# Edge-list one-hot construction rebuilt in whole chunks of five columns with fp16 tensor operands, and an earlier schedule for the first direction's list

A Trainium2 kernel in raw Bass, reviewed for correctness before it was run.

## The reference

~~~python
import numpy as np
import jax
import jax.numpy as jnp
def _softmax(x, axis=-1):
    return jax.nn.softmax(x, axis=axis)
def _gelu(x):
    return jax.nn.gelu(x, approximate=True)
def _silu(x):
    return jax.nn.silu(x)
def _sigmoid(x):
    return jax.nn.sigmoid(x)
def _layernorm(x, axis=-1, eps=1e-05):
    m = jnp.mean(x, axis=axis, keepdims=True)
    v = jnp.var(x, axis=axis, keepdims=True)
    return (x - m) / jnp.sqrt(v + eps)
def _scatter_add(tgt, idx, src, axis=0):
    return tgt.at[idx].add(src)
def _segment_sum(src, seg, n):
    return jax.ops.segment_sum(src, seg, n)
kernel_name = 'mk_gnn_ffn_d1_gnn_r32_d85fd0'
def setup_inputs(seed: int=0):
    np.random.seed(seed)
    _w = jnp.asarray
    def _rec_inputs():
        import jax
        import jax.numpy as jnp
        _gk = jax.random.key(seed)
        x = -6.415e-05 + 1 * jax.random.normal(jax.random.fold_in(_gk, 1), (625, 512), jnp.float32)
        _s = jax.random.randint(jax.random.fold_in(_gk, 2), (5000,), 0, 625, jnp.int32)
        _d = jax.random.randint(jax.random.fold_in(_gk, 3), (5000,), 0, 625, jnp.int32)
        _loop = jnp.arange(625, dtype=jnp.int32)
        src = jnp.concatenate([_s, _d, _loop])
        dst = jnp.concatenate([_d, _s, _loop])
        _o = jnp.argsort(dst, stable=True)
        src = src[_o]
        dst = dst[_o]
        edge_type_8 = jax.random.randint(jax.random.fold_in(_gk, 12), (10625,), 0, 8, jnp.int32)
        return (x, src, dst, edge_type_8)
    x, src, dst, edge_type_8 = _rec_inputs()
    def _L0_gnn_setup():
        import jax, jax.numpy as jnp
        import numpy as np
        N = 625
        E = 5000
        D = 512
        R = 8
        key = jax.random.key(seed)
        ks = jax.random.split(key, 8)
        inp = {'input': jax.random.normal(ks[0], (N, D), dtype=jnp.float32), 'heads': jax.random.randint(ks[1], (E,), 0, N), 'tails': jax.random.randint(ks[2], (E,), 0, N), 'rel': jax.random.randint(ks[3], (E,), 0, R), 'W_self': jax.random.normal(ks[4], (D, D), dtype=jnp.float32) * 0.03, 'b_self': jnp.zeros((D,), dtype=jnp.float32), 'W_rel': jax.random.normal(ks[5], (2 * R, D, D), dtype=jnp.float32) * 0.03, 'b_rel': jnp.zeros((2 * R, D), dtype=jnp.float32)}
        return inp
    _L0_gnn_all = _L0_gnn_setup()
    _L0_gnn_in = {k: v for k, v in _L0_gnn_all.items() if k in ('W_self', 'b_self', 'W_rel', 'b_rel')}
    del _L0_gnn_all
    def _L0_ffn_setup():
        import jax, jax.numpy as jnp
        import numpy as np
        B, S, H, E, F, TOP_K = (4, 64, 512, 16, 1024, 2)
        def _moe_forward(inputs, router_w, gate_w, up_w, down_w):
            b, s, h = inputs.shape
            x = inputs.reshape(-1, h)
            T = x.shape[0]
            router_logits = x @ router_w.T
            top_vals, top_idx = jax.lax.top_k(router_logits, TOP_K)
            weights = jax.nn.softmax(top_vals.astype(jnp.float32), axis=-1)
            combine = jnp.zeros((T, router_w.shape[0]), jnp.float32)
            combine = combine.at[jnp.arange(T)[:, None], top_idx].set(weights)
            def step(acc, ew):
                wg, wu, wd, ce = ew
                hid = jax.nn.silu(x @ wg) * (x @ wu)
                y = hid @ wd
                return (acc + ce[:, None] * y, None)
            out0 = jnp.zeros_like(x)
            out, _ = jax.lax.scan(step, out0, (gate_w, up_w, down_w, combine.T))
            return (out.reshape(b, s, h), router_logits, top_idx)
        key = jax.random.key(seed)
        k0, k1, k2, k3, k4 = jax.random.split(key, 5)
        scale = 0.02
        return {'inputs': jax.random.normal(k0, (B, S, H), dtype=jnp.float32), 'router_w': jax.random.normal(k1, (E, H), dtype=jnp.float32) * scale, 'gate_w': jax.random.normal(k2, (E, H, F), dtype=jnp.float32) * scale, 'up_w': jax.random.normal(k3, (E, H, F), dtype=jnp.float32) * scale, 'down_w': jax.random.normal(k4, (E, F, H), dtype=jnp.float32) * scale}
    _L0_ffn_all = _L0_ffn_setup()
    _L0_ffn_in = {k: v for k, v in _L0_ffn_all.items() if k in ('router_w', 'gate_w', 'up_w', 'down_w')}
    del _L0_ffn_all
    return {'x': x, 'src': src, 'dst': dst, 'edge_type_8': edge_type_8, 'L0_gnn_W_self': _L0_gnn_in['W_self'], 'L0_gnn_b_self': _L0_gnn_in['b_self'], 'L0_gnn_W_rel': _L0_gnn_in['W_rel'], 'L0_gnn_b_rel': _L0_gnn_in['b_rel'], 'L0_ffn_router_w': _L0_ffn_in['router_w'], 'L0_ffn_gate_w': _L0_ffn_in['gate_w'], 'L0_ffn_up_w': _L0_ffn_in['up_w'], 'L0_ffn_down_w': _L0_ffn_in['down_w']}
def reference(x, src, dst, edge_type_8, L0_gnn_W_self, L0_gnn_b_self, L0_gnn_W_rel, L0_gnn_b_rel, L0_ffn_router_w, L0_ffn_gate_w, L0_ffn_up_w, L0_ffn_down_w):
    import jax
    import jax.numpy as jnp
    def _L0_gnn_ref(input, heads, tails, rel, W_self, b_self, W_rel, b_rel):
        import jax, jax.numpy as jnp
        import numpy as np
        N = 625
        E = 5000
        D = 512
        R = 8
        h_self = input @ W_self.T + b_self
        H_all = jnp.einsum('rod,nd->rno', W_rel, input) + b_rel[:, None, :]
        msg_to_heads = H_all[rel, tails]
        msg_to_tails = H_all[rel + R, heads]
        agg = jax.ops.segment_sum(msg_to_heads, heads, num_segments=N) + jax.ops.segment_sum(msg_to_tails, tails, num_segments=N)
        return jax.nn.relu(h_self + agg)
    def _L0_ffn_ref(inputs, router_w, gate_w, up_w, down_w):
        import jax, jax.numpy as jnp
        import numpy as np
        B, S, H, E, F, TOP_K = (4, 64, 512, 16, 1024, 2)
        def _moe_forward(inputs, router_w, gate_w, up_w, down_w):
            b, s, h = inputs.shape
            x = inputs.reshape(-1, h)
            T = x.shape[0]
            router_logits = x @ router_w.T
            top_vals, top_idx = jax.lax.top_k(router_logits, TOP_K)
            weights = jax.nn.softmax(top_vals.astype(jnp.float32), axis=-1)
            combine = jnp.zeros((T, router_w.shape[0]), jnp.float32)
            combine = combine.at[jnp.arange(T)[:, None], top_idx].set(weights)
            def step(acc, ew):
                wg, wu, wd, ce = ew
                hid = jax.nn.silu(x @ wg) * (x @ wu)
                y = hid @ wd
                return (acc + ce[:, None] * y, None)
            out0 = jnp.zeros_like(x)
            out, _ = jax.lax.scan(step, out0, (gate_w, up_w, down_w, combine.T))
            return (out.reshape(b, s, h), router_logits, top_idx)
        out, router_logits, selected_experts = _moe_forward(inputs, router_w, gate_w, up_w, down_w)
        return out
    x = x + _L0_gnn_ref(_layernorm(x, axis=-1), src, dst, edge_type_8, L0_gnn_W_self, L0_gnn_b_self, L0_gnn_W_rel, L0_gnn_b_rel)
    x = x + _L0_ffn_ref(_layernorm(x, axis=-1)[None], L0_ffn_router_w, L0_ffn_gate_w, L0_ffn_up_w, L0_ffn_down_w)[0]
    return x
_drawn_inputs = setup_inputs
def setup_inputs(seed=0):
    import zlib
    import numpy as np
    out = dict(_drawn_inputs(seed))
    spreads = {'L0_gnn_b_self': (0.0, 0.334), 'L0_gnn_b_rel': (0.0, 0.1)}
    factors = {'L0_ffn_router_w': 3.696,
     'L0_ffn_gate_w': 3.525,
     'L0_ffn_up_w': 3.447,
     'L0_ffn_down_w': 3.456}
    for name, (base, spread) in spreads.items():
        noise = np.random.default_rng([zlib.crc32(name.encode()), seed]).standard_normal(out[name].shape)
        drawn = base * np.exp(spread * noise) if base else spread * noise
        out[name] = jnp.asarray(drawn.astype(out[name].dtype))
    for name, factor in factors.items():
        out[name] = (out[name] * factor).astype(out[name].dtype)
    return out
~~~

## The kernel before

This version passed the check below.

Parts that the change does not touch are left out, as marked.

~~~python
from contextlib import ExitStack
import concourse.bass as bass
from concourse import mybir
F32 = mybir.dt.float32
F32R = mybir.dt.float32r
F16 = mybir.dt.float16
I32 = mybir.dt.int32
U32 = mybir.dt.uint32
ALU = mybir.AluOpType
ACT = mybir.ActivationFunctionType
AX = mybir.AxisListType
P = 128
N, D = 625, 512
TP, T = 125, 5
KC = D // P
R = 8
E = 10625
EP, EC = 125, 85
ROUND = 3.0 * 2 ** 22
SPANS = ((0, 0, 4, 9), (0, 4, 8, 9), (1, 0, 3, 7), (1, 3, 5, 5), (1, 5, 7, 5), (1, 7, 8, 3))
NTH = [n - [s[0] for s in SPANS].index(d) for n, (d, _, _, _) in enumerate(SPANS)]
BLOCKS = sum(T * c for _, _, _, c in SPANS)
IN_DIR = [sum(T * c for d, _, _, c in SPANS if d == way) for way in range(2)]
BUCKETS = T * len(SPANS)
ROUNDS = -(-E // (P * min(c for _, _, _, c in SPANS)))
PRODUCTS = 2 * R * T
HOT, HOT_SETS = 5, 3
LISTS = ((1, 5.5), (18, 2.5))
LAG, START, PACE = 3, 17, 3.0
LOW, BIASES = 32, 2 * R
WEIGHTS = 2 * R + 1
BIG = 2.0 ** 14
ROWS, PARTS, HOTS, OUTS = 10, 5, 10, 4
assert BLOCKS % ROWS == 0 and E < BIG
NX, F = 16, 1024
SLOTS = T * P
FC = F // P
MAXOV = (2 * N - NX) // P
TILES = NX + MAXOV
LISTED = TILES + 1
FIXED = 1
AHEAD = 8
GROUPS = NX + FIXED
MAIN = 112
LN_EPS = 1e-5
def build(nc, x, src, dst, edge_type, w_self, b_self, w_rel, b_rel, router_w, gate_w, up_w, down_w, out):
    ctx = ExitStack()
    with ctx:
        def sb(name, shape, dt, c=ctx):
            return c.enter_context(nc.sbuf_tensor(name, shape, dt))
        def ps(name, shape, dt, c):
            return c.enter_context(nc.psum_tensor(name, shape, dt))
        def sem(name):
            return ctx.enter_context(nc.semaphore(name))
        h_dram = nc.dram_tensor("h_dram", [1 + 2 * R * N, D], F32).ap()
        token_dram = nc.dram_tensor("token_dram", [N + 1, D + NX], F32).ap()
# ... lines 57 to 65 left out
        stage_gate = sb("stage_gate", [P, KC, F], F32)
        before = sb("before", [TP, TP], F16)
        ones16 = sb("ones16", [TP, TP], F16)
        slot_iota = sb("slot_iota", [TP, P], F16)
# ... lines 70 to 119 left out
        with ExitStack() as g:
            x_sb = sb("x_sb", [TP, T, D], F32, g)
            xt_hi = sb("xt_hi", [P, KC, N], F32R, g)
            xt_lo = sb("xt_lo", [P, KC, N], F32R, g)
            w_nat = sb("w_nat", [P, 2, KC, D], F32, g)
            wt_hi_sb = sb("wt_hi_sb", [P, 2, KC, D], F32R, g)
            wt_lo_sb = sb("wt_lo_sb", [P, 2, KC, D], F32R, g)
            carry = sb("carry", [TP, T, D], F32, g)
            first = sb("first", [P, 1], F32, g)
            bias_parts = sb("bias_parts", [P, D], F32R, g)
            select = sb("select", [P, BIASES], F32R, g)
            router_t = sb("router_t", [P, KC, NX], F32, g)
            block_iota = sb("block_iota", [EP, max(IN_DIR)], F16, g)
            seg_iota = sb("seg_iota", [P, TP], F32, g)
            place_in = sb("place_in", [EP, 2, EC], F32, g)
            held = sb("held", [EP, 2, EC], F32, g)
            first_block = sb("first_block", [EP, 2, EC], F32, g)
            told0 = sb("told0", [EP, 2, EC], F16, g)
            told1 = sb("told1", [EP, 2, EC], F32, g)
            n_rounds = sb("n_rounds", [1, 1], I32, g)
            def w_load(sp, j, signal):
                w = w_rel[j] if j < 2 * R else w_self
                sp.dma_start(w_nat[:, j % 2], w.rearrange("(c p) o -> p c o", p=P)).then_inc(signal, 16)
            with ExitStack() as f:
                iota_i = sb("iota_i", [P, P], I32, f)
                e_seg = sb("e_seg", [EP, 2, EC], I32, f)
                e_type = sb("e_type", [EP, EC], I32, f)
                e_tile = sb("e_tile", [EP, 2, EC], F32, f)
                e_in = sb("e_in", [EP, 2, EC], F32, f)
                e_first = sb("e_first", [EP, 2, EC], F32, f)
                e_rel = sb("e_rel", [EP, EC], F32, f)
                e_past = sb("e_past", [EP, len(SPANS), EC], F32, f)
                bucket = sb("bucket", [EP, 2, EC], F32, f)
                big16 = sb("big16", [EP, EP], F16, f)
                shift = sb("shift", [TP, T], F32, f)
                bucket_iota = sb("bucket_iota", [EP, BUCKETS], F32, f)
                bucket_hot = sb("bucket_hot", [EP, BUCKETS, EC], F16, f)
                rank_part = sb("rank_part", [EP, EC], F32, f)
                totals = sb("totals", [EC, BUCKETS], F16, f)
                crow = sb("crow", [1, BUCKETS], F32, f)
                per_block = sb("per_block", [1, 2, BUCKETS], F32, f)
# ... lines 161 to 168 left out
                PARTS_OF = ((0, 0, 2), (1, 2, 5), (1, 5, 6))
                def token_columns(a, t):
                    return a[:, :, t * TP:(t + 1) * TP]
                def turned(t):
                    return p_t[:, t % 2, 0:KC * TP].rearrange("p (c n) -> p c n", c=KC)
                block = f.enter_context(nc.Block())
                @block.sync
                def _(sp):
                    sp.dma_start(e_seg[:, 0], src.rearrange("(p c) -> p c", p=EP)).then_inc(edge_loaded, 16)
                    sp.dma_start(e_seg[:, 1], dst.rearrange("(p c) -> p c", p=EP)).then_inc(edge_loaded, 16)
                    sp.dma_start(e_type[:], edge_type.rearrange("(p c) -> p c", p=EP)).then_inc(edge_loaded, 16)
                    rows = x.rearrange("(t p) d -> p t d", p=TP)
                    sp.dma_start(x_sb[0:MAIN], rows[0:MAIN]).then_inc(x_loaded, 16)
                    sp.dma_start(x_sb[MAIN:TP], rows[MAIN:TP]).then_inc(x_loaded, 16)
                    sp.wait_ge(edge_consts, 1)
                    for row in (0, LOW):
                        sp.dma_start(bias_f[row:row + BIASES], b_rel).then_inc(bias_loaded, 16)
                    w_load(sp, 0, first_w_loaded)
                    for t in range(T):
                        sp.dma_start(carry[:, t], b_self.rearrange("(a d) -> a d", a=1).to_broadcast([TP, D])).then_inc(carry_loaded, 16)
                    sp.dma_start(router_t[:], router_w.rearrange("(c p) e -> p c e", p=P)).then_inc(small_loaded, 16)
                    sp.wait_ge(route_consts, 1)
# ... lines 191 to 201 left out
                def _(pool):
                    q = nc.gpsimd
                    q.memset(bias_f[:], 0.0).then_inc(edge_consts, 1)
                    q.iota(iota_i[:], [[1, P]], base=0, channel_multiplier=0).then_inc(consts_ready, 1)
                    q.memset(ones[:], 1.0).then_inc(consts_ready, 1)
                    pool.wait_ge(consts_ready, 2)
                    q.tensor_copy(bucket_iota[:], iota_i[0:EP, 0:BUCKETS]).then_inc(edge_consts, 1)
                    q.affine_select(out=ident[:], in_=ones[:], compare_op=ALU.is_equal, fill=0.0, base=0,
                                    pattern=[[-1, P]], channel_multiplier=1).then_inc(consts_ready, 1)
                    q.affine_select(out=before[:], in_=ones[0:TP, 0:TP], compare_op=ALU.is_gt, fill=0.0, base=0,
# ... lines 212 to 215 left out
                    q.tensor_scalar(big16[:], ident[0:EP, 0:EP], BIG, None, ALU.mult).then_inc(consts_ready, 1)
                    for n, (d, low, _, c) in enumerate(SPANS):
                        if low == 0:
                            q.memset(held[:, d], float(c * P))
                            i = q.memset(first_block[:, d], 0.0)
                    i.then_inc(edge_consts, 1)
                    q.memset(first[:], 1.0)
                    q.memset(zero_rows[:], 0.0).then_inc(route_consts, 1)
                    for n, (_, _, _, c) in enumerate(SPANS):
                        q.memset(per_block[:, 0, n * T:(n + 1) * T], 1 / (c * P))
                        i = q.memset(per_block[:, 1, n * T:(n + 1) * T], (c * P + 1) / 2 / (c * P))
                    i.then_inc(edge_consts, 1)
                    q.tensor_copy(block_iota[:], iota_i[0:EP, 1:1 + max(IN_DIR)])
                    q.tensor_copy(seg_iota[:], iota_i[:, 1:1 + TP])
                    q.iota(token_id_i[:], [[TP, T]], base=1, channel_multiplier=1)
                    link("pool", pool, q.iota(spare_row_i[:], [[0, 1]], base=N + 1, channel_multiplier=1))
                    q.tensor_copy(token_id[:], token_id_i[:])
                    q.tensor_copy(spare_row[:], spare_row_i[:])
                    q.tensor_copy(expert_iota[:], iota_i[0:TP, 0:NX])
                    q.tensor_copy(slot_iota[:], iota_i[0:TP, 0:P])
                    q.tensor_copy(tile_iota[:], iota_i[0:1, 0:LISTED])
                @block.vector
                def _(dve):
                    v = nc.vector
                    dve.wait_ge(edge_loaded, 48)
                    link("dve", dve, v.tensor_scalar(e_tile[:], e_seg[:], (TP - 1) / 2, 1 / TP, ALU.subtract, ALU.mult))
                    link("dve", dve, v.tensor_scalar(e_tile[:], e_tile[:], ROUND, None, ALU.add))
                    v.tensor_scalar(e_tile[:], e_tile[:], ROUND, None, ALU.subtract)
                    for n, (d, low, _, c) in enumerate(SPANS):
                        if low:
                            i = v.tensor_scalar(e_past[:, n], e_type[:], float(low), None, ALU.is_ge)
                    link("dve", dve, i)
                    for d in range(2):
                        i = v.tensor_copy(bucket[:, d], e_tile[:, d])
                    link("dve", dve, i)
                    for k in range(1, len(SPANS)):
                        steps_of = [n for n, s in enumerate(SPANS) if s[1] and NTH[n] == k]
                        for n in steps_of:
                            d = SPANS[n][0]
                            i = v.scalar_tensor_tensor(bucket[:, d], e_past[:, n], float(T), bucket[:, d], ALU.mult, ALU.add)
                        if steps_of:
                            link("dve", dve, i)
                    dve.wait_ge(edge_consts, 2)
                    for d in range(2):
                        of_dir = [n for n, s in enumerate(SPANS) if s[0] == d]
                        n_b = T * len(of_dir)
                        v.tensor_tensor(bucket_hot[:, T * of_dir[0]:T * of_dir[0] + n_b], bucket[:, d].unsqueeze(1).to_broadcast([EP, n_b, EC]),
                                        bucket_iota[:, 0:n_b].unsqueeze(2).to_broadcast([EP, n_b, EC]), ALU.is_equal).then_inc(hot_ready, 1)
                    def blocks_and_told():
                        dve.wait_ge(edge_consts, 3)
                        v.tensor_scalar(e_rel[:], e_type[:], float(P), None, ALU.mult)
                        i = v.scalar_tensor_tensor(e_in[:], e_tile[:], -float(TP), e_seg[:], ALU.mult, ALU.add)
                        for k in range(1, len(SPANS)):
                            steps_of = [n for n, s in enumerate(SPANS) if s[1] and NTH[n] == k]
                            for n in steps_of:
                                d, _, _, c = SPANS[n]
                                i = v.scalar_tensor_tensor(first_block[:, d], e_past[:, n], float(T * SPANS[n - 1][3]), first_block[:, d], ALU.mult, ALU.add)
                                if c != SPANS[n - 1][3]:
                                    i = v.scalar_tensor_tensor(held[:, d], e_past[:, n], float(P * (c - SPANS[n - 1][3])), held[:, d], ALU.mult, ALU.add)
                            if steps_of:
                                link("dve", dve, i)
                        for d in range(2):
                            told = (told0, told1)[d]
                            v.tensor_scalar(told[:, 0], e_seg[:, 1 - d], 1.0, None, ALU.add)
                            v.scalar_tensor_tensor(told[:, 1], e_in[:, d], float(1 + P * R * d), e_rel[:], ALU.add, ALU.add)
                        link("dve", dve, v.tensor_tensor(e_first[:], e_tile[:], held[:], ALU.mult))
                        v.scalar_tensor_tensor(first_block[:], e_first[:], 1 / P, first_block[:], ALU.mult, ALU.add)
                    def normal(t):
                        link("dve", dve, v.bn_stats(stats[:, t], x_sb[:, t]))
                        link("dve", dve, v.bn_aggr(meanvar[:, t], stats[:, t]))
                        v.tensor_scalar(rstd[:, t:t + 1], meanvar[:, t, 1:2], LN_EPS, None, ALU.add).then_inc(var_ready, 1)
                    def scales(t):
                        dve.wait_ge(root_ready, t + 1)
                        link("dve", dve, v.reciprocal(rstd[:, t:t + 1], rstd[:, t:t + 1]))
                        v.tensor_scalar(shift[:, t:t + 1], meanvar[:, t, 0:1], -1.0, rstd[:, t:t + 1],
                                        ALU.mult, ALU.mult).then_inc(scale_ready, 1)
                    def low_columns(t):
# ... lines 293 to 295 left out
                    def ranks(k):
                        d, n, past = PARTS_OF[k]
                        dve.wait_ge(ranks_full, k + 1)
                        into = rank_part[:] if k == 2 else place_in[:, d]
                        v.tensor_reduce(into, p_ranks[0:EP, 0:past - n, 0:T * EC].rearrange("p n (b c) -> p c n b", b=T),
                                        AX.XY, ALU.max).then_inc(ranks_taken, 1)
                    dve.wait_ge(x_loaded, 32)
                    normal(0)
# ... lines 304 to 354 left out
                def _(pe):
# ... lines 356 to 368 left out
                    def ranks(k):
# ... lines 370 to 372 left out
                        for s in range(n, past):
# ... lines 374 to 376 left out
                            for b in range(T):
                                i = m.matmul(p_ranks[0:EP, s - n, b * EC:(b + 1) * EC],
                                             totals[:, T * s + b:T * s + b + 1].to_broadcast([EC, EP]), before[0:EC, 0:EC],
                                             start=False, stop=(b == T - 1))
                        i.then_inc(ranks_full, 1)
                    pe.wait_ge(totals_ready, 1)
                    m.matmul(p_counts, ones16[0:EC, 0:1], totals[:], start=True, stop=True).then_inc(counts_full, 1)
                    turn(0)
                    ranks(0)
                    for t in range(1, T):
                        turn(t)
                    ranks(1)
                    ranks(2)
            with ExitStack() as f:
                temp = sb("temp", [EP, 2, 2, EC], F32, f)
                lane = sb("lane", [EP, 2, EC], F32, f)
                block_at = sb("block_at", [EP, 2, EC], F32, f)
                lane_hot = sb("lane_hot", [EP, HOT_SETS, HOT, P], F16, f)
                told_hot = sb("told_hot", [EP, HOT_SETS, HOT, 2 * max(IN_DIR)], F16, f)
                rel_of = sb("rel_of", [P, max(IN_DIR)], F32, f)
                seg_of = sb("seg_of", [P, BLOCKS], F32, f)
                row_of = sb("row_of", [P, BLOCKS], I32, f)
                h_sb = sb("h_sb", [TP, OUTS, D], F32, f)
                rows_sb = sb("rows_sb", [P, ROWS, D], F32, f)
                rows_hi = sb("rows_hi", [P, PARTS, D], F32R, f)
                rows_lo = sb("rows_lo", [P, PARTS, D], F32R, f)
                seg_hot = sb("seg_hot", [P, HOTS, TP], F32R, f)
                xt2 = w_nat[:, 1].rearrange("p c d -> p (c d)")[:, 0:2 * KC * TP].rearrange("p (b c n) -> p b c n", b=2, c=KC)
                p_sum = ps("p_sum", [P, T, 512], F32, f)
                p_h = ps("p_h", [P, 2, 512], F32, f)
                p_list = ps("p_list", [P, 512], F32, f)
                p_logits = p_list[0:TP, 0:T * NX].rearrange("p (t e) -> p t e", t=T)
                tile_of = [t for _, _, _, c in SPANS for t in range(T) for _ in range(c)]
                span_at = {sum(T * s[3] for s in SPANS[:n]): n for n in range(len(SPANS))}
# ... lines 411 to 413 left out
                def made(n):
                    return (R * SPANS[n][0] + SPANS[n][2]) * T
                at, taken = 0.0, []
                for i in range(PRODUCTS + 1):
                    if i > START:
                        at = min(at + PACE, sum(T * s[3] for k, s in enumerate(SPANS) if made(k) <= i - LAG))
                    taken.append(int(at))
                def due(i):
                    return taken[max(i, 0)]
                def columns(d, i):
                    begin, each = LISTS[d]
                    return max(0, min(EC, int(each * (i - begin))))
                def chunks(d, i):
                    return range(columns(d, i) // HOT, columns(d, i + 1) // HOT)
                rounds = nc.values_load(n_rounds[0:1, 0:1], min_val=1, max_val=ROUNDS)
                with nc.Fori(0, rounds) as q:
                    with nc.Block() as block:
                        @block.sync
                        def _(sp):
                            def store(i):
                                at = 1 + i * TP
                                sp.wait_ge(h_taken, i + 1)
                                sp.dma_start(h_dram[at:at + MAIN, :], h_sb[0:MAIN, i % OUTS]).then_inc(h_stored[i % OUTS], 16)
                                sp.dma_start(h_dram[at + MAIN:at + TP, :], h_sb[MAIN:TP, i % OUTS]).then_inc(h_stored[i % OUTS], 16)
                            for j in range(2 * R):
                                if j:
# ... lines 440 to 460 left out
                        def _(dve):
                            v = nc.vector
                            done = 0
                            def then(instruction):
                                nonlocal done
                                done += 1
                                instruction.then_inc(steps, 1)
                                dve.wait_ge(steps, done)
                            def w_rest(j, dc):
                                dve.wait_ge(w_high, KC * j + dc + 1)
                                if j == 2 * R:
                                    v.scalar_tensor_tensor(wt_lo_sb[:, j % 2, dc], w_nat[:, j % 2, dc], first[:, 0:1], wt_hi_sb[:, j % 2, dc].bitcast(F32),
                                                           ALU.mult, ALU.subtract).then_inc(w_low, 1)
                                    return
                                v.tensor_tensor(wt_lo_sb[:, j % 2, dc], w_nat[:, j % 2, dc], wt_hi_sb[:, j % 2, dc].bitcast(F32),
                                                ALU.subtract).then_inc(w_low, 1)
                            def places():
                                here, nth = temp[:, 0], temp[:, 1]
                                v.tensor_tensor(here, place_in[:], held[:], ALU.is_lt)
                                then(v.tensor_scalar(nth, place_in[:], (P - 1) / 2, 1 / P, ALU.subtract, ALU.mult))
                                then(v.tensor_scalar(nth, nth, ROUND, None, ALU.add))
                                v.tensor_scalar(nth, nth, ROUND, None, ALU.subtract)
                                then(v.scalar_tensor_tensor(here, place_in[:], 0.0, here, ALU.is_ge, ALU.mult))
                                v.scalar_tensor_tensor(lane[:], nth, -float(P), place_in[:], ALU.mult, ALU.add)
                                then(v.scalar_tensor_tensor(nth, nth, 1.0, first_block[:], ALU.add, ALU.add))
                                then(v.tensor_tensor(block_at[:], nth, here, ALU.mult))
                            def column(d, c):
                                n, k, wide = (EC // HOT) * d + c // HOT, c % HOT, IN_DIR[d]
                                if k == 0 and n >= HOT_SETS:
                                    dve.wait_ge(list_taken, n - HOT_SETS + 1)
                                v.tensor_scalar(lane_hot[:, n % HOT_SETS, k], slot_iota[:], lane[:, d, c:c + 1], None, ALU.is_equal)
                                if d == 0:
                                    i = v.scalar_tensor_tensor(told_hot[:, n % HOT_SETS, k, 0:2 * wide].rearrange("p (a b) -> p a b", a=2),
                                                               block_iota[:, 0:wide].unsqueeze(1).to_broadcast([EP, 2, wide]), block_at[:, d, c:c + 1],
                                                               told0[:, :, c:c + 1].to_broadcast([EP, 2, wide]), ALU.is_equal, ALU.mult)
                                else:
                                    for what in range(2):
                                        i = v.tensor_scalar(told_hot[:, n % HOT_SETS, k, what * wide:(what + 1) * wide], block_iota[:, 0:wide],
                                                            block_at[:, d, c:c + 1], told1[:, what, c:c + 1], ALU.is_equal, ALU.mult)
                                if k == HOT - 1:
                                    i.then_inc(list_hot, 1)
                            def read_list(d):
                                wide, at = IN_DIR[d], IN_DIR[0] * d
                                node, rel_seg, rel = p_list[:, 0:wide], p_list[:, wide:2 * wide], rel_of[:, 0:wide]
                                dve.wait_ge(list_taken, (EC // HOT) * (d + 1))
                                then(v.tensor_scalar(rel, rel_seg, (P - 1) / 2, 1 / P, ALU.subtract, ALU.mult))
                                then(v.tensor_scalar(rel, rel, ROUND, None, ALU.add))
                                then(v.tensor_scalar(rel, rel, ROUND, None, ALU.subtract))
                                v.scalar_tensor_tensor(seg_of[:, at:at + wide], rel, -float(P), rel_seg, ALU.mult, ALU.add)
                                v.scalar_tensor_tensor(row_of[:, at:at + wide], rel, float(N), node, ALU.mult, ALU.add).then_inc(rows_ready, 1)
                                dve.wait_ge(rows_ready, d + 1)
                            def message(b):
                                if b >= HOTS:
                                    dve.wait_ge(block_done, b - HOTS + 1)
                                v.tensor_scalar(seg_hot[:, b % HOTS], seg_iota[:], seg_of[:, b:b + 1], None, ALU.is_equal)
                                dve.wait_ge(part_hi, b + 1)
                                if b >= PARTS:
# ... lines 518 to 520 left out
                            def normal(t):
                                dve.wait_ge(block_done, last_span + (t + 1) * last_in_tile)
                                then(v.tensor_tensor(carry[:, t], p_sum[0:TP, t], carry[:, t], ALU.add))
                                then(v.scalar_tensor_tensor(x2[:, t], carry[:, t], 0.0, x_sb[:, t], ALU.max, ALU.add))
                                then(v.bn_stats(stats[:, t], x2[:, t]))
                                then(v.bn_aggr(meanvar[:, t], stats[:, t]))
                                v.tensor_scalar(rstd[:, t:t + 1], meanvar[:, t, 1:2], LN_EPS, None, ALU.add).then_inc(var2_ready, 1)
                                dve.wait_ge(root2_ready, t + 1)
                                then(v.reciprocal(rstd[:, t:t + 1], rstd[:, t:t + 1]))
                                v.tensor_scalar(xn[:, t], x2[:, t], meanvar[:, t, 0:1], rstd[:, t:t + 1],
                                                ALU.subtract, ALU.mult).then_inc(ln2_ready, 1)
                            for dc in range(KC):
                                w_rest(0, dc)
                            places()
                            for i in range(PRODUCTS):
                                j, t = i // T, i % T
                                if t:
                                    w_rest(j + 1, t - 1)
                                for d in range(2):
                                    for c in range(columns(d, i), columns(d, i + 1)):
                                        column(d, c)
                                    if columns(d, i - 1) < EC and columns(d, i) == EC:
                                        read_list(d)
                                for b in range(due(i), due(i + 1)):
                                    message(b)
                            for b in range(due(PRODUCTS), last_span):
                                message(b)
                            for t in range(T):
                                for k in range(last_in_tile):
                                    message(last_span + t * last_in_tile + k)
                                if t:
                                    normal(t - 1)
                            normal(T - 1)
# ... lines 554 to 558 left out
                        def _(act):
                            s = nc.scalar
                            def w_main(j, dc):
                                if j and dc == 0:
                                    act.wait_ge(w_loaded[j % 2], 16 * ((j + 1) // 2))
                                if j == 2 * R:
                                    s.activation(wt_hi_sb[:, j % 2, dc], w_nat[:, j % 2, dc], ACT.Copy, scale=first[:, 0:1]).then_inc(w_high, 1)
                                    return
                                s.copy(wt_hi_sb[:, j % 2, dc], w_nat[:, j % 2, dc]).then_inc(w_high, 1)
                            def take(i):
# ... lines 569 to 606 left out
                        def _(pe):
                            m = nc.tensor
                            def product(i):
                                j, at = i // T, slice((i % T) * TP, (i % T + 1) * TP)
                                if i >= 2:
                                    pe.wait_ge(h_taken, i - 1)
                                o = p_h[0:TP, i % 2]
                                m.matmul(o, select[:, j:j + 1].to_broadcast([P, TP]), bias_parts[:], start=True, stop=False)
                                for dc in range(KC):
                                    if i % T == 0:
                                        pe.wait_ge(w_low, KC * j + dc + 1)
                                    m.matmul(o, xt_hi[:, dc, at], wt_hi_sb[:, j % 2, dc], start=False, stop=False)
                                    m.matmul(o, xt_hi[:, dc, at], wt_lo_sb[:, j % 2, dc], start=False, stop=False)
                                    n = m.matmul(o, xt_lo[:, dc, at], wt_hi_sb[:, j % 2, dc], start=False, stop=(dc == KC - 1))
                                n.then_inc(h_full, 1)
                            def list_chunk(d, n):
                                nth, wide = (EC // HOT) * d + n, 2 * IN_DIR[d]
                                pe.wait_ge(list_hot, nth + 1)
                                if d and n == 0:
                                    pe.wait_ge(rows_ready, d)
                                for k in range(HOT):
                                    c = n * HOT + k
                                    i = m.matmul(p_list[:, 0:wide], lane_hot[:, nth % HOT_SETS, k], told_hot[:, nth % HOT_SETS, k, 0:wide],
                                                 start=(c == 0), stop=(c == EC - 1))
                                i.then_inc(list_taken, 1)
                            def message(b):
                                o = p_sum[0:TP, tile_of[b]]
                                pe.wait_ge(part_lo, b + 1)
                                m.matmul(o, seg_hot[:, b % HOTS], rows_hi[:, b % PARTS], start=(b in first_of_tile), stop=False)
                                m.matmul(o, seg_hot[:, b % HOTS], rows_lo[:, b % PARTS], start=False,
                                         stop=(b >= last_span and (b - last_span + 1) % last_in_tile == 0)).then_inc(block_done, 1)
                            def turn(t):
                                pe.wait_ge(ln2_ready, t + 1)
                                if t >= 2:
                                    pe.wait_ge(x2_copied, t - 1)
                                else:
                                    pe.wait_ge(h_taken, PRODUCTS - 1 + t)
                                for dc in range(KC):
# ... lines 645 to 651 left out
                            def self_product(t):
                                at, k = slice(t * TP, (t + 1) * TP), (2 * R) % 2
                                for dc in range(KC):
                                    if t == 0:
                                        pe.wait_ge(w_low, KC * 2 * R + dc + 1)
                                    m.matmul(p_sum[0:TP, t], xt_hi[:, dc, at], wt_hi_sb[:, k, dc], start=False, stop=False)
                                    m.matmul(p_sum[0:TP, t], xt_hi[:, dc, at], wt_lo_sb[:, k, dc], start=False, stop=False)
                                    m.matmul(p_sum[0:TP, t], xt_lo[:, dc, at], wt_hi_sb[:, k, dc], start=False, stop=False)
                            for i in range(PRODUCTS):
                                product(i)
                                for d in range(2):
                                    for n in chunks(d, i - 1):
                                        list_chunk(d, n)
                                for b in range(due(i - 1), due(i)):
# ... lines 666 to 681 left out
        with ExitStack() as g:
# ... lines 683 to 746 left out
            with ExitStack() as f:
# ... lines 748 to 850 left out
                def _(dve):
# ... lines 852 to 873 left out
                    iota = expert_iota[:].unsqueeze(1).to_broadcast([TP, T, NX])
                    def wide(a):
                        return a.unsqueeze(2).to_broadcast([TP, T, NX])
                    for c in range(2):
# ... lines 878 to 953 left out
                    v.scalar_tensor_tensor(tile_column[:], within, float(NX), group, ALU.mult, ALU.add)
                    v.tensor_scalar(later_tiles[:], end[0:1, GROUPS - 1:GROUPS], float(NX), None, ALU.subtract).then_inc(list_ready, 1)
                    dve.wait_ge(list_ready, 1)
                    def next_inputs(e):
# ... lines 958 to 960 left out
                    def down_inputs(e):
                        h_low(e)
                        low("d", e, 0)
                        low("d", e, 1)
                    def body(e, nth):
                        if nth == 1:
                            h_low(0)
# ... lines 968 to 995 left out
                def _(act):
# ... lines 997 to 1007 left out
                    def x_high(e):
# ... lines 1009 to 1014 left out
                        s.copy(xs_hi[:].rearrange("p c n -> p (c n)"), p_x[:]).then_inc(xt_hi_ready, 1)
                        s.copy(rows_of_tokens[:], slot_rows[:, 0, bass.ds(column, 1)]).then_inc(token_rows_ready, 1)
                    def silus(e):
                        act.wait_ge(done["g"], e + 1)
# ... lines 1019 to 1046 left out
                    def next_inputs(e, past=False):
# ... lines 1048 to 1056 left out
                        high("u", e, 1)
                    def body(e, nth, past=False):
                        h_high(e - 1)
                        if nth != 1:
# ... lines 1061 to 1089 left out
                def _(pe):
# ... lines 1091 to 1127 left out
                    def down(e, first, last=False):
# ... lines 1129 to 1132 left out
                        for c in range(FC):
                            if c % 4 == 0:
                                pe.wait_ge(ht_lo_ready, 2 * e + c // 4 + 1)
                                pe.wait_ge(split_lo[key], 2 * at + c // 4 + 1)
                            m.matmul(p_y[:], hs_hi[:, c], hi[:, c], start=(c == 0), stop=False)
                            m.matmul(p_y[:], hs_hi[:, c], lo[:, c], start=False, stop=False)
                            i = m.matmul(p_y[:], hs_lo[:, c], hi[:, c], start=False, stop=(c == FC - 1))
                        i.then_inc(done["d"], 1)
                    def body(e, nth, last):
                        turn_hidden(e - 1)
                        pe.wait_ge(silu_ready, 2 * e)
# ... lines 1144 to 1165 left out
NAMES = ["x", "src", "dst", "edge_type_8", "L0_gnn_W_self", "L0_gnn_b_self", "L0_gnn_W_rel", "L0_gnn_b_rel",
         "L0_ffn_router_w", "L0_ffn_gate_w", "L0_ffn_up_w", "L0_ffn_down_w"]
def kernel(**inputs):
# ... lines 1169 to 1174 left out
    args = [nc.dram_tensor(n, a.shape, mybir.dt.from_np(a.dtype), kind="ExternalInput").ap() for n, a in arrays.items()]
    out = nc.dram_tensor("out", (N + P, D), F32, kind="ExternalOutput").ap()
# ... lines 1177 to 1180 left out
~~~

## The change

The change builds the one-hot operands of the edge-list matmuls a chunk of `HOT` columns at a time instead of one column at a time. `lane`, `block_at` and `told` become fp16. `lane_iota` and `block_iota` are widened over `HOT`, so plain `tensor_tensor` instructions with the five columns innermost replace the per-column scalar instructions. The PE reads each column back through a strided view. As this should lighten VectorE's load, the first list is paced at 8 columns per product instead of 5.5 and is read five products sooner.

~~~diff
--- before.py
+++ after.py
@@ -24,9 +24,9 @@
 BUCKETS = T * len(SPANS)
 ROUNDS = -(-E // (P * min(c for _, _, _, c in SPANS)))
 PRODUCTS = 2 * R * T
 HOT, HOT_SETS = 5, 3
-LISTS = ((1, 5.5), (18, 2.5))
+LISTS = ((1, 8), (18, 2.5))
 LAG, START, PACE = 3, 17, 3.0
 LOW, BIASES = 32, 2 * R
 WEIGHTS = 2 * R + 1
 BIG = 2.0 ** 14
@@ -128,15 +128,15 @@
             first = sb("first", [P, 1], F32, g)
             bias_parts = sb("bias_parts", [P, D], F32R, g)
             select = sb("select", [P, BIASES], F32R, g)
             router_t = sb("router_t", [P, KC, NX], F32, g)
-            block_iota = sb("block_iota", [EP, max(IN_DIR)], F16, g)
+            lane_iota = sb("lane_iota", [EP, P, HOT], F16, g)
+            block_iota = sb("block_iota", [EP, max(IN_DIR), HOT], F16, g)
             seg_iota = sb("seg_iota", [P, TP], F32, g)
             place_in = sb("place_in", [EP, 2, EC], F32, g)
             held = sb("held", [EP, 2, EC], F32, g)
             first_block = sb("first_block", [EP, 2, EC], F32, g)
-            told0 = sb("told0", [EP, 2, EC], F16, g)
-            told1 = sb("told1", [EP, 2, EC], F32, g)
+            told = sb("told", [EP, 2, 2, EC], F16, g)
             n_rounds = sb("n_rounds", [1, 1], I32, g)
             def w_load(sp, j, signal):
                 w = w_rel[j] if j < 2 * R else w_self
                 sp.dma_start(w_nat[:, j % 2], w.rearrange("(c p) o -> p c o", p=P)).then_inc(signal, 16)
@@ -224,9 +224,10 @@
                     for n, (_, _, _, c) in enumerate(SPANS):
                         q.memset(per_block[:, 0, n * T:(n + 1) * T], 1 / (c * P))
                         i = q.memset(per_block[:, 1, n * T:(n + 1) * T], (c * P + 1) / 2 / (c * P))
                     i.then_inc(edge_consts, 1)
-                    q.tensor_copy(block_iota[:], iota_i[0:EP, 1:1 + max(IN_DIR)])
+                    q.tensor_copy(block_iota[:], iota_i[0:EP, 1:1 + max(IN_DIR)].unsqueeze(2).to_broadcast([EP, max(IN_DIR), HOT]))
+                    q.tensor_copy(lane_iota[:], iota_i[0:EP].unsqueeze(2).to_broadcast([EP, P, HOT]))
                     q.tensor_copy(seg_iota[:], iota_i[:, 1:1 + TP])
                     q.iota(token_id_i[:], [[TP, T]], base=1, channel_multiplier=1)
                     link("pool", pool, q.iota(spare_row_i[:], [[0, 1]], base=N + 1, channel_multiplier=1))
                     q.tensor_copy(token_id[:], token_id_i[:])
@@ -274,11 +275,10 @@
                                     i = v.scalar_tensor_tensor(held[:, d], e_past[:, n], float(P * (c - SPANS[n - 1][3])), held[:, d], ALU.mult, ALU.add)
                             if steps_of:
                                 link("dve", dve, i)
                         for d in range(2):
-                            told = (told0, told1)[d]
-                            v.tensor_scalar(told[:, 0], e_seg[:, 1 - d], 1.0, None, ALU.add)
-                            v.scalar_tensor_tensor(told[:, 1], e_in[:, d], float(1 + P * R * d), e_rel[:], ALU.add, ALU.add)
+                            v.tensor_scalar(told[:, d, 0], e_seg[:, 1 - d], 1.0, None, ALU.add)
+                            v.scalar_tensor_tensor(told[:, d, 1], e_in[:, d], float(1 + P * R * d), e_rel[:], ALU.add, ALU.add)
                         link("dve", dve, v.tensor_tensor(e_first[:], e_tile[:], held[:], ALU.mult))
                         v.scalar_tensor_tensor(first_block[:], e_first[:], 1 / P, first_block[:], ALU.mult, ALU.add)
                     def normal(t):
                         link("dve", dve, v.bn_stats(stats[:, t], x_sb[:, t]))
@@ -388,12 +388,13 @@
                     ranks(1)
                     ranks(2)
             with ExitStack() as f:
                 temp = sb("temp", [EP, 2, 2, EC], F32, f)
-                lane = sb("lane", [EP, 2, EC], F32, f)
-                block_at = sb("block_at", [EP, 2, EC], F32, f)
-                lane_hot = sb("lane_hot", [EP, HOT_SETS, HOT, P], F16, f)
-                told_hot = sb("told_hot", [EP, HOT_SETS, HOT, 2 * max(IN_DIR)], F16, f)
+                lane = sb("lane", [EP, 2, EC], F16, f)
+                block_at = sb("block_at", [EP, 2, EC], F16, f)
+                lane_hot = sb("lane_hot", [EP, HOT_SETS, P, HOT], F16, f)
+                block_hot = sb("block_hot", [EP, max(IN_DIR), HOT], F16, f)
+                told_hot = sb("told_hot", [EP, HOT_SETS, 2, max(IN_DIR), HOT], F16, f)
                 rel_of = sb("rel_of", [P, max(IN_DIR)], F32, f)
                 seg_of = sb("seg_of", [P, BLOCKS], F32, f)
                 row_of = sb("row_of", [P, BLOCKS], I32, f)
                 h_sb = sb("h_sb", [TP, OUTS, D], F32, f)
@@ -483,23 +484,20 @@
                                 then(v.scalar_tensor_tensor(here, place_in[:], 0.0, here, ALU.is_ge, ALU.mult))
                                 v.scalar_tensor_tensor(lane[:], nth, -float(P), place_in[:], ALU.mult, ALU.add)
                                 then(v.scalar_tensor_tensor(nth, nth, 1.0, first_block[:], ALU.add, ALU.add))
                                 then(v.tensor_tensor(block_at[:], nth, here, ALU.mult))
-                            def column(d, c):
-                                n, k, wide = (EC // HOT) * d + c // HOT, c % HOT, IN_DIR[d]
-                                if k == 0 and n >= HOT_SETS:
-                                    dve.wait_ge(list_taken, n - HOT_SETS + 1)
-                                v.tensor_scalar(lane_hot[:, n % HOT_SETS, k], slot_iota[:], lane[:, d, c:c + 1], None, ALU.is_equal)
-                                if d == 0:
-                                    i = v.scalar_tensor_tensor(told_hot[:, n % HOT_SETS, k, 0:2 * wide].rearrange("p (a b) -> p a b", a=2),
-                                                               block_iota[:, 0:wide].unsqueeze(1).to_broadcast([EP, 2, wide]), block_at[:, d, c:c + 1],
-                                                               told0[:, :, c:c + 1].to_broadcast([EP, 2, wide]), ALU.is_equal, ALU.mult)
-                                else:
-                                    for what in range(2):
-                                        i = v.tensor_scalar(told_hot[:, n % HOT_SETS, k, what * wide:(what + 1) * wide], block_iota[:, 0:wide],
-                                                            block_at[:, d, c:c + 1], told1[:, what, c:c + 1], ALU.is_equal, ALU.mult)
-                                if k == HOT - 1:
-                                    i.then_inc(list_hot, 1)
+                            def list_columns(d, n):
+                                nth, wide, at = (EC // HOT) * d + n, IN_DIR[d], slice(n * HOT, (n + 1) * HOT)
+                                def rows(a, count):
+                                    return a.unsqueeze(1).to_broadcast([EP, count, HOT])
+                                if nth >= HOT_SETS:
+                                    dve.wait_ge(list_taken, nth - HOT_SETS + 1)
+                                v.tensor_tensor(block_hot[:, 0:wide], block_iota[:, 0:wide], rows(block_at[:, d, at], wide), ALU.is_equal)
+                                then(v.tensor_tensor(lane_hot[:, nth % HOT_SETS], lane_iota[:], rows(lane[:, d, at], P), ALU.is_equal))
+                                for what in range(2):
+                                    i = v.tensor_tensor(told_hot[:, nth % HOT_SETS, what, 0:wide], block_hot[:, 0:wide],
+                                                        rows(told[:, d, what, at], wide), ALU.mult)
+                                i.then_inc(list_hot, 1)
                             def read_list(d):
                                 wide, at = IN_DIR[d], IN_DIR[0] * d
                                 node, rel_seg, rel = p_list[:, 0:wide], p_list[:, wide:2 * wide], rel_of[:, 0:wide]
                                 dve.wait_ge(list_taken, (EC // HOT) * (d + 1))
@@ -536,10 +534,10 @@
                                 j, t = i // T, i % T
                                 if t:
                                     w_rest(j + 1, t - 1)
                                 for d in range(2):
-                                    for c in range(columns(d, i), columns(d, i + 1)):
-                                        column(d, c)
+                                    for n in chunks(d, i):
+                                        list_columns(d, n)
                                     if columns(d, i - 1) < EC and columns(d, i) == EC:
                                         read_list(d)
                                 for b in range(due(i), due(i + 1)):
                                     message(b)
@@ -619,16 +617,16 @@
                                     m.matmul(o, xt_hi[:, dc, at], wt_lo_sb[:, j % 2, dc], start=False, stop=False)
                                     n = m.matmul(o, xt_lo[:, dc, at], wt_hi_sb[:, j % 2, dc], start=False, stop=(dc == KC - 1))
                                 n.then_inc(h_full, 1)
                             def list_chunk(d, n):
-                                nth, wide = (EC // HOT) * d + n, 2 * IN_DIR[d]
+                                nth, wide = (EC // HOT) * d + n, IN_DIR[d]
                                 pe.wait_ge(list_hot, nth + 1)
                                 if d and n == 0:
                                     pe.wait_ge(rows_ready, d)
                                 for k in range(HOT):
                                     c = n * HOT + k
-                                    i = m.matmul(p_list[:, 0:wide], lane_hot[:, nth % HOT_SETS, k], told_hot[:, nth % HOT_SETS, k, 0:wide],
-                                                 start=(c == 0), stop=(c == EC - 1))
+                                    i = m.matmul(p_list[:, 0:2 * wide].rearrange("p (a b) -> p a b", a=2), lane_hot[:, nth % HOT_SETS, :, k],
+                                                 told_hot[:, nth % HOT_SETS, :, 0:wide, k], start=(c == 0), stop=(c == EC - 1))
                                 i.then_inc(list_taken, 1)
                             def message(b):
                                 o = p_sum[0:TP, tile_of[b]]
                                 pe.wait_ge(part_lo, b + 1)
~~~

## The check

The check is the build for the chip, then a run in the instruction-level simulator with its race detector on. The run must end, and the outputs must be finite and agree with the reference within bounds. The ways it can end:

A. it passes
B. a data race: two accesses to the same memory (SBUF, PSUM or DRAM) that nothing orders, a PSUM bank conflict among them
C. a semaphore race: a wait that different increments can meet, or an increment or clear that is not ordered with a wait and can change what the wait sees
D. deadlock or hang: instructions wait on each other for ever, whether the build finds the cycle, the simulator stops, or the run times out
E. NaN or inf turns up in an output or on the way
F. wrong values: finite, but they differ from the reference by more than the check allows
G. a read of memory that was never written or still holds another tile's data, or an access out of bounds
H. the build refuses the kernel: no space, an operand or instruction that the hardware rules do not allow, or a check of the builder such as low-precision accumulation
I. the chip stops the program with an error

## The review, before the run

**Schedule and deadlock.** With `LISTS[0] = (1, 8)`, `columns(0, i)` is 8 at i=2, 80 at i=11 and 85 at i=12.
- `chunks(0, i)` for i=1..11 gives {0}, {1,2}, {3}, {4,5}, {6,7}, {8}, {9,10}, {11}, {12,13}, {14,15}, {16}. All 17 chunks appear once.
- VectorE and the PE use the same function, the PE one product later through `chunks(d, i - 1)`.
- The tightest slot waits are chunk 7 at i=5, which needs chunk 4 (taken after `product(5)`), and chunk 15 at i=10, which needs chunk 12 (taken after `product(10)`).
- Those products wait for `w_low` up to 8 and 12. VectorE raised it in iterations 1..4 and 6..9, so there is no cycle.
- `read_list(0)` runs at i=12 and needs chunk 16, taken after `product(12)`. Before, it ran at i=17 behind `product(17)`, the same phase of the weight cycle.
- Direction 1 keeps its pace: chunk 16 at i=51, `read_list(1)` at i=52.

**Slots.** `lane_hot` and `told_hot` have three sets. VectorE waits `list_taken, nth - HOT_SETS + 1`, which means chunk nth-3 is finished. The PE increments once per chunk, on its fifth matmul. `list_hot` rises once per chunk on the last `told_hot` write, behind the other writes on the same in-order engine.

**`block_hot`, single buffered.** Its write carries no semaphore, but the following `then(...lane_hot...)` is waited for before the multiplies read it. `places()` already relies on this: the unsignalled `nth` subtract, one `then`, then `lane` reads `nth`. The next chunk overwrites `block_hot` after the earlier multiplies on the same engine. That is write-after-read in program order, as with `lane` reading `nth` before `nth` is rewritten in place.

**`steps`.** 34 more increments go through `then`, and `done` counts them in the same function. The per-round reset is not shown, but the old code already needed one.

**`p_list`.** Direction 1 still waits `rows_ready, d` before its `start`. The output is 180 or 200 fp32 columns in one bank. The group still starts at c=0 and stops at c=84.

**Layout.** Stationary `lane_hot[:, s, :, k]` is [125, 128] with step 5. Moving `told_hot[:, s, :, 0:wide, k]` is [125, 2, wide], with steps 500 and 5. The output is viewed as [128, 2, wide], so nodes land in columns 0..wide-1 and `rel_seg` in the next `wide`, exactly where `read_list` looks. Only written columns are read.

**fp16 range.** The lane is 0..127, even for edges outside the round, since it is a remainder. `block_at` is 0..100. The node number is at most 625. The largest `told` entry is 124 + 1 + 1024 + 896 = 2045, under 2048, so every integer is exact. An absent edge has `block_at` zero, and `block_iota` starts at 1, so nothing matches. Each list cell receives at most one non-zero term.

**Constants.** Pool writes `lane_iota` and `block_iota` in the first Block, after its wait on `iota_i`. They are read only in the loop's later Blocks, as `block_iota` was before. Both `told` halves are written in that first Block too.

**Operand rules.** The broadcasts have the form already used for `bucket_hot`. Both VectorE inputs start at partition 0. There is no PSUM write from VectorE.

**Space, the least certain point.** `lane_iota` adds 1280 bytes per partition, `block_iota` 800 and `block_hot` 1000. `told`, `lane` and `block_at` give back 1020, so about 2 KiB net.
- The visible message-phase tensors total about 166 KB of the roughly 208 KiB that the Trainium skill's SBUF page calls usable.
- `stage_gate` adds 16 KiB, and `x2` and `xn`, if sized like `x_sb`, 20 KB more. That leaves several KB for small tensors whose declarations are hidden.
- It should fit, but this cannot be closed from the lines shown.

Chances: A 88%, B 3%, C 1%, D 2%, E 0.5%, F 1.5%, G 0.5%, H 3%, I 0.5%.

Forecast: A

## The result

The version failed with a data race.

~~~text
RaceCondition: Single-core race (core 0)
WRITE(block_hot) without proper synchronization with prior op READ(block_hot) which is DVE instruction #89, but this WRITE is only synchronized with DVE instructions through #87.
Prior Instruction I-1524 : DVE TensorTensor out=[dt.float16@told_hot_set+500:[[3000, 125], [1, 450]]] in=[dt.float16@block_hot_set:[[500, 125], [1, 450]], dt.float16@told_set+85:[[340, 125], [0, 90], [1, 5]]] op=AluOpType.mult  update:S[list_hot]++1
Current Instruction I-1527 : DVE TensorTensor out=[dt.float16@block_hot_set:[[500, 125], [1, 450]]] in=[dt.float16@block_iota_set:[[500, 125], [1, 450]], dt.float16@block_at_set+5:[[170, 125], [0, 90], [1, 5]]] op=AluOpType.is_equal 
~~~

## The repair

A later version passed the same check. Against the failing version:

~~~diff
--- before.py
+++ after.py
@@ -386,19 +386,19 @@
                     for t in range(1, T):
                         turn(t)
                     ranks(1)
                     ranks(2)
             with ExitStack() as f:
                 temp = sb("temp", [EP, 2, 2, EC], F32, f)
                 lane = sb("lane", [EP, 2, EC], F16, f)
                 block_at = sb("block_at", [EP, 2, EC], F16, f)
                 lane_hot = sb("lane_hot", [EP, HOT_SETS, P, HOT], F16, f)
-                block_hot = sb("block_hot", [EP, max(IN_DIR), HOT], F16, f)
+                block_hot = sb("block_hot", [EP, 2, max(IN_DIR), HOT], F16, f)
                 told_hot = sb("told_hot", [EP, HOT_SETS, 2, max(IN_DIR), HOT], F16, f)
                 rel_of = sb("rel_of", [P, max(IN_DIR)], F32, f)
                 seg_of = sb("seg_of", [P, BLOCKS], F32, f)
                 row_of = sb("row_of", [P, BLOCKS], I32, f)
                 h_sb = sb("h_sb", [TP, OUTS, D], F32, f)
                 rows_sb = sb("rows_sb", [P, ROWS, D], F32, f)
                 rows_hi = sb("rows_hi", [P, PARTS, D], F32R, f)
                 rows_lo = sb("rows_lo", [P, PARTS, D], F32R, f)
                 seg_hot = sb("seg_hot", [P, HOTS, TP], F32R, f)
@@ -485,22 +485,24 @@
                                 v.scalar_tensor_tensor(lane[:], nth, -float(P), place_in[:], ALU.mult, ALU.add)
                                 then(v.scalar_tensor_tensor(nth, nth, 1.0, first_block[:], ALU.add, ALU.add))
                                 then(v.tensor_tensor(block_at[:], nth, here, ALU.mult))
                             def list_columns(d, n):
                                 nth, wide, at = (EC // HOT) * d + n, IN_DIR[d], slice(n * HOT, (n + 1) * HOT)
                                 def rows(a, count):
                                     return a.unsqueeze(1).to_broadcast([EP, count, HOT])
                                 if nth >= HOT_SETS:
                                     dve.wait_ge(list_taken, nth - HOT_SETS + 1)
-                                v.tensor_tensor(block_hot[:, 0:wide], block_iota[:, 0:wide], rows(block_at[:, d, at], wide), ALU.is_equal)
+                                if nth >= 2:
+                                    dve.wait_ge(list_hot, nth - 1)
+                                v.tensor_tensor(block_hot[:, nth % 2, 0:wide], block_iota[:, 0:wide], rows(block_at[:, d, at], wide), ALU.is_equal)
                                 then(v.tensor_tensor(lane_hot[:, nth % HOT_SETS], lane_iota[:], rows(lane[:, d, at], P), ALU.is_equal))
                                 for what in range(2):
-                                    i = v.tensor_tensor(told_hot[:, nth % HOT_SETS, what, 0:wide], block_hot[:, 0:wide],
+                                    i = v.tensor_tensor(told_hot[:, nth % HOT_SETS, what, 0:wide], block_hot[:, nth % 2, 0:wide],
                                                         rows(told[:, d, what, at], wide), ALU.mult)
                                 i.then_inc(list_hot, 1)
                             def read_list(d):
                                 wide, at = IN_DIR[d], IN_DIR[0] * d
                                 node, rel_seg, rel = p_list[:, 0:wide], p_list[:, wide:2 * wide], rel_of[:, 0:wide]
                                 dve.wait_ge(list_taken, (EC // HOT) * (d + 1))
                                 then(v.tensor_scalar(rel, rel_seg, (P - 1) / 2, 1 / P, ALU.subtract, ALU.mult))
                                 then(v.tensor_scalar(rel, rel, ROUND, None, ALU.add))
                                 then(v.tensor_scalar(rel, rel, ROUND, None, ALU.subtract))
~~~

## Which parts matter

Each of these was run through the same check:

- only the part of the repair at lines 395 to 395 (from `block_hot = sb("block_hot", [EP, max(IN_DIR), HOT], F16, f)`) of the failing version: was refused by the build ("IndexError: slice (Some(0), Some(90), None) for dimension 1 is out of range [0, 2] for [125, 2, 100, 5] /   line 1175, in kernel: build(nc, *args, out) /   line 461, in build: @block.vector")
- only the part of the repair at lines 494 to 497 (from `v.tensor_tensor(block_hot[:, 0:wide], block_iota[:, 0:wide], rows(bloc`) of the failing version: was refused by the build ("IndexError: slice (Some(0), Some(90), None) for dimension 2 is out of range [0, 5] for [125, 100, 5] /   line 1177, in kernel: build(nc, *args, out) /   line 461, in build: @block.vector")

## Why

**The lines.** `block_hot` has one slot:

`block_hot = sb("block_hot", [EP, max(IN_DIR), HOT], F16, f)`

Every call of `list_columns` writes it, and the two `ALU.mult` instructions read it at the end of the call. Only the second multiply signals, through `i.then_inc(list_hot, 1)`. The next call writes `block_hot` again with no VectorE wait on `list_hot`.

**Which trips.** The offsets in the message identify the two instructions.
- The reader has `told_set+85` and `told_hot_set+500`. `told[:, 0, 1, 0:5]` starts at 85, and `what` = 1 in set 0 starts at 100 × 5 = 500. It is the second multiply of chunk 0 of direction 0, issued at i = 1.
- The writer has `block_at_set+5`, so it is the `ALU.is_equal` of chunk 1, issued at i = 2.

**The count.** Chunk 0 issues four VectorE instructions in order: the `block_hot` write, the `lane_hot` write inside `then(...)`, then two multiplies. The last wait that covers VectorE itself is the one in `then`. If the second multiply is #89, the `lane_hot` write is #87. That matches "only synchronized with DVE instructions through #87".

Before chunk 1's write, VectorE also runs `w_rest(1, 1)`, which waits for `w_high` from ScalarE. The message shows that this wait does not carry VectorE past #87. `if nth >= HOT_SETS` skips the `list_taken` wait for chunk 1. From chunk 3 on, that wait reaches only chunk nth-3, which does not cover chunk nth-1.

The faster first list in `LISTS` is not the cause: at 5.5 columns per product, chunks 0 and 1 would still fall at i = 1 and i = 2, with the same `w_rest(1, 1)` between them (not run).

**The repair.** It makes two slots, indexed `nth % 2`, and adds `dve.wait_ge(list_hot, nth - 1)` for `nth >= 2`. Chunk nth reuses the slot of chunk nth-2. That chunk's second multiply makes `list_hot` increment number nth-1, and its first multiply precedes it on the same engine. Chunks 0 and 1 use different slots, so the reported pair no longer overlaps. This orders the accesses; it does not merely silence the check.

**The parts.** Neither part builds alone. The allocation and the indexing must agree in rank, so both IndexErrors concern shape and do not rank the two ideas.

**Not settled.**
- The added wait may be redundant. With two slots, the `then` on chunk nth-1's `lane_hot` already follows chunk nth-2's multiplies. The checker accepted the same in-order reasoning when chunk 0's multiplies read #86 after a wait on #87. Two slots without the wait: not run.
- One slot with `if nth >= 1: dve.wait_ge(list_hot, nth)` before the write should also order it. Not run.
- In `places()`, `lane` reads `nth` and the next instruction rewrites `nth` with no wait, and that passed before. There the rewriting instruction follows directly and itself reads `nth` in place. Nothing shown says which difference the checker acts on.

## On a chip

Nothing shown measures harm from this write-after-read on a chip. The Trainium skill's "VectorE: DVE Perf Modes" page says that the pipeline flush is not a data-visibility fence, but its measured stale results are reads after writes, and one intervening VectorE instruction removed them. In the reported pair the `w_rest` subtract lies between reader and writer, while chunks 1 and 2 at i = 2 have nothing between them, so harm there can be neither shown nor excluded.

## The review in hindsight

The review named the right buffer, under "`block_hot`, single buffered", and then closed it wrongly: "The next chunk overwrites `block_hot` after the earlier multiplies on the same engine. That is write-after-read in program order, as with `lane` reading `nth` before `nth` is rewritten in place." It assumed that program order on VectorE settles any write-after-read. It took one passing pair in `places()` as proof, although there the next instruction rewrites `nth` in place and reads it too.

The rest of the printed code did not settle that assumption. The kernel uses `then` where a VectorE step reads what an earlier one wrote, and its waits before `seg_hot`, `lane_hot` and `told_hot` are reused are for the PE's reads, so neither shows that a same-engine write-after-read needs no wait.

Asking what the last wait covering VectorE itself was before chunk 1's write would have given `then(...lane_hot...)`. Two reads of `block_hot` that VectorE does not wait for follow it, and `list_hot`, which marks their end, is waited for in the lines shown only by the PE. The review's own schedule, {0} then {1,2}, put those chunks side by side below the `nth >= HOT_SETS` guard.

The remaining checks hold up: the repaired version kept that schedule, layout and fp16 ranges, and it passed. The space doubt did not come true, since the build got through.

## What to carry to other kernels

When a change adds a scratch tile that one engine both writes and reads, treat its reuse as a hazard of its own: find a wait that covers the final read, and check that it precedes the next write. A wait that covers the scratch's write, or a slot wait that reaches several trips back, does not by itself cover the latest reads. One same-engine pair that passed the race detector elsewhere does not clear a pair of a different form.
